# A change to a kernel

A Trainium2 kernel in raw Bass. Each change is traced through the code before it is run; then its result is given, and at the end why.

## The inputs

The reference program's inputs, by name, type and shape:

~~~text
L0_attn_a_x: float32 [4, 512, 128]
L0_attn_a_in_proj_w: float32 [256, 128]
L0_attn_a_conv_w: float32 [128, 8]
L0_attn_a_conv_b: float32 [128]
L0_attn_a_x_proj_w: float32 [40, 128]
L0_attn_a_dt_proj_w: float32 [128, 8]
L0_attn_a_dt_proj_b: float32 [128]
L0_attn_a_A_log: float32 [128, 16]
L0_attn_a_D_param: float32 [128]
L0_attn_a_out_proj_w: float32 [128, 128]
L0_attn_a_ln1_g: float32 [128]
L0_attn_a_ln1_b: float32 [128]
L0_attn_a_ln2_g: float32 [128]
L0_attn_a_ln2_b: float32 [128]
L0_attn_a_w1: float32 [512, 128]
L0_attn_a_b1: float32 [512]
L0_attn_a_w2: float32 [128, 512]
L0_attn_a_b2: float32 [128]
L0_attn_b_ln1_g: float32 [128]
L0_attn_b_ln1_b: float32 [128]
L0_attn_b_Wqkv: float32 [128, 384]
L0_attn_b_bqkv: float32 [384]
L0_attn_b_Wo: float32 [128, 128]
L0_attn_b_bo: float32 [128]
L0_attn_b_ln2_g: float32 [128]
L0_attn_b_ln2_b: float32 [128]
L0_attn_b_W1: float32 [128, 512]
L0_attn_b_b1: float32 [512]
L0_attn_b_W2: float32 [512, 128]
L0_attn_b_b2: float32 [128]
L0_ffn_gate_w: float32 [128, 24]
L0_ffn_gate_b: float32 [24]
L0_ffn_w1: float32 [24, 128, 512]
L0_ffn_b1: float32 [24, 512]
L0_ffn_w2: float32 [24, 512, 128]
L0_ffn_b2: float32 [24, 128]
~~~

## The kernel

This version passes the check below. Parts that the changes do not touch are left out, as marked.

~~~python
from contextlib import ExitStack
import numpy as np
import concourse.bass as bass
from concourse import mybir
P = 128
D = 128
NB = 4
T = 512
TT = T // P
NT = NB * TT
NS = 16
NCONV = 8
# ... lines 13 to 15 left out
NE = 24
TOPK = 2
SLOT_TILES = (NB * T * TOPK - NE) // P + NE
# ... lines 19 to 23 left out
LEAD = 4
# ... lines 25 to 27 left out
I32 = mybir.dt.int32
U32 = mybir.dt.uint32
# ... lines 30 to 32 left out
class Core:
    def __init__(self, nc, ctx, io):
        self.nc, self.ctx, self.io = nc, ctx, io
        self.retired = []
        self.bank = ctx.enter_context(nc.psum_tensor("bank", [P, 8, T], F32))
        self.X = self.sb("X", [P, NT, D])
        self.ident = self.sb("ident", [P, P])
        self.identb = self.sb("identb", [P, P], BF16)
        self.half = self.sb("half", [P, NT])
        self.ones_row = self.sb("ones_row", [1, P])
# ... lines 43 to 54 stand in the diff
    def sb(self, name, shape, dt=F32, ctx=None):
        return (ctx or self.ctx).enter_context(self.nc.sbuf_tensor(name, shape, dt))
    def sem(self, name, ctx=None):
        return (ctx or self.ctx).enter_context(self.nc.semaphore(name))
    def tiles(self, k):
        return self.bank[:, k, :].rearrange("p (t n) -> p t n", n=P)
class Stage:
    def __init__(self, core, tag):
        self.core, self.tag, self.ctx = core, tag, ExitStack()
        self.leading, self.sems = [], []
    def sb(self, name, shape, dt=F32):
        return self.core.sb(f"{self.tag}_{name}", shape, dt, self.ctx)
    def sem(self, name):
        s = self.core.sem(f"{self.tag}_{name}", self.ctx)
        self.sems.append(s)
        return s
    def lead(self, name):
        s = self.sem(name)
        self.leading.append(s)
        return s
# ... lines 75 to 79 left out
        self.core.retired = self.sems
class Norm:
    def __init__(self, st, name):
# ... lines 83 to 90 left out
        self.normed = st.sem(name + "_normed")
def apart(eng, core):
    eng.sem_inc(core.apart, 1)
def norm_vector(v, ln, src, dst):
    with v.Fori(0, NB) as b:
        for t in range(TT):
            v.bn_stats(row(ln.stats, b * TT + t), row(src, b * TT + t)).then_inc(ln.stats_done, 1)
    v.wait_ge(ln.stats_done, NT)
    for i in range(NT):
        v.bn_aggr(ln.mv[:, i, :], ln.stats[:, i, :]).then_inc(ln.mean_var_ready, 1)
    v.wait_ge(ln.mean_var_ready, NT)
    v.wait_ge(ln.rstd_ready, 1)
    for i in range(NT):
        v.tensor_scalar(dst[:, i, :], src[:, i, :], ln.mv[:, i, 0:1], ln.rs[:, i:i + 1],
                        ALU.subtract, ALU.mult).then_inc(ln.normed, 1)
def norm_pool(g, core, ln):
    g.wait_ge(ln.mean_var_ready, NT)
    g.tensor_scalar(ln.ve[:], ln.mv[:, :, 1], EPS, None, ALU.add).then_inc(ln.var_eps_ready, 1)
    g.wait_ge(ln.var_eps_ready, 1)
    g.tensor_tensor(ln.rs[:], ln.ve[:], core.half[:], ALU.pow).then_inc(ln.rstd_ready, 1)
def row(x, i):
    return x[:, bass.ds(i, 1), :].rearrange("p a n -> p (a n)")
def mamba(core):
    nc, io, bank, X = core.nc, core.io, core.bank, core.X
    st = Stage(core, "m")
# ... lines 116 to 142 left out
    token_major = lambda x: x.rearrange("p b (t d) -> p (b t) d", d=D)
    UN, UT = token_major(work[:, 0:NB, :]), work[:, NB:2 * NB, :]
    EXPV, RELU = work[:, 0:NB, :], work[:, NB:2 * NB, :]
    decay, h, c_sb, hc = (work[:, 2 * i:2 * i + 2, :] for i in range(4))
    YZ = work[:, 0:NB, :]
# ... lines 148 to 154 stand in the diff
    ln_x, ln_1, ln_2 = Norm(st, "ln_x"), Norm(st, "ln_1"), Norm(st, "ln_2")
    un_turned, uT_ready, xin_ready, z_ready = map(st.sem, ("un_turned", "uT_ready", "xin_ready", "z_ready"))
    xpad_ready, sz_ready, conv_ready, xc_ready = map(st.lead, ("xpad_ready", "sz_ready", "conv_ready", "xc_ready"))
    dt_ready, dt_copied, bc_ready, bc_split = map(st.lead, ("dt_ready", "dt_copied", "bc_ready", "bc_split"))
    split_step = st.sem("split_step")
    dpre_ready, abs_ready, exp_ready, relu_ready = map(st.lead, ("dpre_ready", "abs_ready", "exp_ready", "relu_ready"))
    onep_ready, lnv_ready, delta_step, dx_ready = map(st.sem, ("onep_ready", "lnv_ready", "delta_step", "dx_ready"))
    b_ready, c_ready, decay_ready, dbx_ready = map(st.lead, ("b_ready", "c_ready", "decay_ready", "dbx_ready"))
    h_ready, c_copied, hc_ready, hc_summed = map(st.lead, ("h_ready", "c_copied", "hc_ready", "hc_summed"))
    y_ready = st.sem("y_ready")
    yz_ready, proj_ready, xa_ready, xa_added = map(st.sem, ("yz_ready", "proj_ready", "xa_ready", "xa_added"))
    xa_turned, xaT_ready, h1_ready, h1_relu = map(st.lead, ("xa_turned", "xaT_ready", "h1_ready", "h1_relu"))
    ffn_ready, x_done, b2_added = st.lead("ffn_ready"), st.lead("x_done"), st.sem("b2_added")
    with st.ctx, nc.Block() as block:
        W_LOADS = 12
        @block.sync
        def _(sp):
            sp.dma_start(X[:], io["x"].rearrange("b (t p) d -> p (b t) d", p=P)).then_inc(x_in, 16)
            sp.dma_start(core.ident[:], io["ident"]).then_inc(core.consts_in, 16)
            sp.dma_start(pick_s[:], io["pick"]).then_inc(pick_in, 16)
            sp.dma_start(a_neg[:], io["a_log"]).then_inc(alog_in, 16)
            sp.dma_start(win[:], io["in_proj_t"]).then_inc(w_in, 16)
            sp.dma_start(convw[:], io["conv_w"]).then_inc(vec_in, 16)
            sp.dma_start(vec[:], io["vec_a"]).then_inc(vec_in, 16)
            sp.dma_start(wx[:, 0:RANK], io["x_proj_t"][:, 0:RANK]).then_inc(w_in, 16)
            for r in range(3):
                sp.dma_start(wx[:, RANK + 32 * r:RANK + 32 * r + 32],
                             io["x_proj_t"][:, RANK:RANK + 32]).then_inc(w_in, 16)
            sp.dma_start(wdt[:], io["dt_proj_t"]).then_inc(w_in, 16)
            sp.dma_start(wout[:], io["out_proj_t"]).then_inc(w_in, 16)
            sp.dma_start(w1[:], io["a_w1_t"]).then_inc(w_in, 16)
            sp.dma_start(b1[:], io["a_b1_t"]).then_inc(w_in, 16)
            sp.dma_start(w2[:], io["a_w2_t"].rearrange("(f p) n -> p f n", p=P)).then_inc(w_in, 16)
            sp.dma_start(b2[:], io["a_b2"].partition_broadcast(P)).then_inc(w_in, 16)
            sp.dma_start(core.identb[:], io["identb"]).then_inc(w_in, 16)
            for e in range(0, NE, LOAD_EXPERTS):
                sp.dma_start(core.w1all[:, e:e + LOAD_EXPERTS, :],
                             io["e_w1"][e:e + LOAD_EXPERTS].rearrange("e d f -> d e f")).then_inc(core.experts_in, 16)
# ... lines 193 to 208 stand in the diff
            g.wait_ge(ln_x.normed, NT)
            g.wait_ge(w_in, 16 * W_LOADS)
            g.tensor_tensor(X[:], X[:], b2[:].unsqueeze(1).to_broadcast([P, NT, D]), ALU.add).then_inc(b2_added, 1)
            with g.Fori(0, NS) as n:
                for b in range(NB):
# ... lines 214 to 217 left out
                    g.tensor_tensor(hc[:, b % 2, :], h[:, b % 2, :], c_sb[:, b % 2, :],
                                    ALU.mult).then_inc(hc_ready, 1)
            norm_pool(g, core, ln_2)
            g.wait_ge(b2_added, 1)
            for b in range(NB):
                g.tensor_tensor(X[:, b * TT:b * TT + TT, :], X[:, b * TT:b * TT + TT, :],
                                XA[:, b * TT:b * TT + TT, :], ALU.add).then_inc(xa_added, 1)
        @block.scalar
        def _(act):
# ... lines 227 to 260 left out
            with act.Fori(0, NS) as n:
                for b in range(NB):
# ... lines 263 to 265 left out
                    act.activation(decay[:, b % 2, :], DELTA[:, b, :], ACT.Exp,
                                   scale=a_neg[:, bass.ds(n, 1)]).then_inc(decay_ready, 1)
# ... lines 268 to 284 left out
        def _(v):
            v.wait_ge(core.consts_in, 16)
            v.wait_ge(vec_in, 32)
            for j in range(NCONV):
                v.tensor_scalar(taps[:, j, :], core.ident[:], convw[:, j:j + 1], None, ALU.mult).then_inc(taps_ready, 1)
            v.tensor_scalar(dskip[:], core.ident[:], vec[:, DSKIP:DSKIP + 1], None, ALU.mult).then_inc(taps_ready, 1)
# ... lines 291 to 293 left out
            v.wait_ge(ln_x.normed, NT)
            norm_vector(v, ln_1, X1, UN)
            def split(b):
# ... lines 297 to 309 left out
                v.tensor_scalar(RELU[:, b, :], bank[:, 6, :], vec[:, DTB:DTB + 1], 0.0,
                                ALU.add, ALU.max).then_inc(relu_ready, 1)
            v.wait_ge(pick_in, 16)
            v.tensor_copy(pick[:], pick_s[:].unsqueeze(2).to_broadcast([96, 32, P])).then_inc(pick_ready, 1)
# ... lines 314 to 316 left out
            v.tensor_scalar(a_neg[:], a_neg[:], -1.0, None, ALU.mult).then_inc(a_ready, 1)
            v.wait_ge(exp_ready, LEAD + 1)
            v.tensor_scalar(DX[:], EXPV, 1.0, None, ALU.add).then_inc(onep_ready, 1)
# ... lines 320 to 327 left out
            v.tensor_tensor(DELTA[:], DELTA[:], RELU, ALU.add).then_inc(delta_step, 1)
            v.wait_ge(delta_step, 3)
            v.wait_ge(xc_ready, LEAD + NB)
            v.tensor_tensor(DX[:], DELTA[:], XC[:], ALU.mult).then_inc(dx_ready, 1)
            v.wait_ge(dx_ready, 1)
            with v.Fori(0, NS) as n:
                for b in range(NB):
                    k = n * NB + b
                    v.wait_ge(b_ready, LEAD + k + 1)
                    v.tensor_tensor(bank[:, 4 + b % 2, :], bank[:, 4 + b % 2, :], DX[:, b, :],
                                    ALU.mult).then_inc(dbx_ready, 1)
# ... lines 339 to 341 left out
                    v.tensor_tensor_scan(h[:, b % 2, :], decay[:, b % 2, :], bank[:, 4 + b % 2, :],
                                         0.0, ALU.mult, ALU.add).then_inc(h_ready, 1)
            v.wait_ge(y_ready, 1)
            for b in range(NB):
                v.tensor_tensor(YZ[:, b, :], bank[:, b, :], SZ[:, b, :], ALU.mult).then_inc(yz_ready, 1)
            for b in range(NB):
                v.wait_ge(proj_ready, b + 1)
                v.tensor_tensor(XA[:, b * TT:b * TT + TT, :], core.tiles(4 + b), X1[:, b * TT:b * TT + TT, :],
                                ALU.add).then_inc(xa_ready, 1)
# ... lines 351 to 353 left out
            with v.Fori(0, NB // 2) as i:
                for p in range(2):
                    b = i * 2 + p
                    v.wait_ge(ffn_ready, LEAD + b + 1)
                    v.tensor_tensor(X[:, bass.ds(b * TT, TT), :], X[:, bass.ds(b * TT, TT), :], core.tiles(p),
                                    ALU.add).then_inc(x_done, 1)
            v.wait_ge(x_done, LEAD + NB)
        @block.tensor
        def _(pe):
            pe.wait_ge(w_in, 16 * W_LOADS)
            pe.wait_ge(core.consts_in, 16)
            for b in range(NB):
                pe.wait_ge(ln_1.normed, b * TT + TT)
# ... lines 367 to 369 left out
            def project(b):
                pe.wait_ge(uT_ready, b + 1)
                pe.wait_ge(xpad_ready, LEAD + b)
                pe.matmul(bank[:, 4, :], win[:, 0:D], UT[:, b, :], start=True, stop=True).then_inc(xin_ready, 1)
                pe.wait_ge(sz_ready, LEAD + b)
                pe.matmul(bank[:, 5, :], win[:, D:2 * D], UT[:, b, :], start=True, stop=True).then_inc(z_ready, 1)
            def convolve(b):
                pe.wait_ge(xpad_ready, LEAD + b + 1)
                pe.wait_ge(xc_ready, LEAD + b)
                for j in range(NCONV):
                    mm = pe.matmul(bank[:, 0, :], taps[:, j, :], xpad[:, j:j + T],
                                   start=(j == 0), stop=(j == NCONV - 1))
                mm.then_inc(conv_ready, 1)
# ... lines 383 to 428 left out
            for b in range(2, NB):
                pe.wait_ge(hc_ready, LEAD + NS * NB - NB + b + 1)
                mm = pe.matmul(bank[:, b, :], core.ident[:], hc[:, b % 2, :],
                               start=False, stop=True, skip_group_check=True)
            mm.then_inc(y_ready, 1)
            for b in range(NB):
                pe.wait_ge(yz_ready, b + 1)
                for t in range(TT):
                    mm = pe.matmul(core.tiles(4 + b)[:, t, :], YZ[:, b, t * P:t * P + P], wout[:], start=True, stop=True)
                mm.then_inc(proj_ready, 1)
            for b in range(NB):
                pe.wait_ge(ln_2.normed, b * TT + TT)
# ... lines 441 to 449 left out
            def feed_forward(b, p):
                pe.wait_ge(h1_relu, LEAD + FB * b + FB)
                pe.wait_ge(x_done, LEAD + b - 1)
                for t in range(TT):
                    for f in range(FB):
                        mm = pe.matmul(core.tiles(p)[:, t, :], hT[p][:, f, t * P:t * P + P], w2[:, f, :],
                                       start=(f == 0), stop=(f == FB - 1))
                mm.then_inc(ffn_ready, 1)
# ... lines 458 to 462 left out
                    hidden(i * 2 + p)
                    feed_forward(i * 2 + p - 1, 1 - p)
            feed_forward(NB - 1, 1)
# ... lines 466 to 472 stand in the diff
    b2all = st.sb("b2all", [P, NE, D])
    iota_e = st.sb("iota_e", [P, NE, NT])
    thresh = st.sb("thresh", [P, NE, NT])
    reset = st.sb("reset", [P, NE * NT])
    iota_j = st.sb("iota_j", [1, SLOT_TILES, NE])
    below = st.sb("below", [P, P], BF16)
    onesb = st.sb("onesb", [P, P], BF16)
    XF = st.sb("XF", [P, NT, D])
    score = st.sb("score", [P, NT, NE])
    best = st.sb("best", [P, NT, 8])
    best_at = st.sb("best_at", [P, NT, 8], U32)
    value = st.sb("value", [P, NT, TOPK])
    expert = st.sb("expert", [P, NT, TOPK])
    chosen = [st.sb(f"chosen{k}", [P, NE, NT]) for k in range(TOPK)]
# ... lines 487 to 489 left out
    before = st.sb("before", [P, NE * NT], BF16)
    total = st.sb("total", [P, NE], BF16)
    filled = st.sb("filled", [P, NE, NT])
    ntile = st.sb("ntile", [P, NE])
    tile_end = st.sb("tile_end", [P, NE])
    tile_start = st.sb("tile_start", [P, NE])
# ... lines 496 to 502 stand in the diff
    gdiff = st.sb("gdiff", [P, NT])
    gexp = st.sb("gexp", [P, NT])
    gsum = st.sb("gsum", [P, NT])
    gate = st.sb("gate", [P, TOPK, NT])
    xs = st.sb("xs", [P, 4, D])
    xsT = st.sb("xsT", [P, 2, P])
    w1b = st.sb("w1b", [P, 4, FF])
    b1b = st.sb("b1b", [P, 4, FB])
    b2b = st.sb("b2b", [P, 4, D])
    hid = st.sb("hid", [P, 2, FB * P])
# ... lines 513 to 532 stand in the diff
            step(j, j)
        with eng.Fori(1, SLOT_TILES // 4 - 1) as i:
            for q in range(4):
                step(i * 4 + q, q, loop=True)
        for j in range(SLOT_TILES - 4, STEPS):
            step(j, j % 4)
    def has(j, lag, loop):
        return loop or 0 <= j - lag < SLOT_TILES
    with st.ctx, core.nc.Block() as block:
        @block.sync
        def _(sp):
            sp.dma_start(gate_w[:], io["gate_w"]).then_inc(gate_in, 16)
            sp.dma_start(gate_b[:], io["gate_b"].partition_broadcast(P)).then_inc(gate_in, 16)
            for dst, name in ((iota_e, "iota_e"), (thresh, "thresh"), (iota_j, "iota_j")):
                n = dst.shape[0]
                sp.dma_start(dst[:].rearrange("p a b -> p (a b)"), io[name].partition_broadcast(n)).then_inc(tables_in, 16)
            sp.dma_start(reset[:], io["reset"].partition_broadcast(P)).then_inc(tables_in, 16)
            sp.dma_start(below[:], io["below"]).then_inc(tables_in, 16)
# ... lines 551 to 590 stand in the diff
                act.wait_ge(turned, b + 1)
                act.activation(xT[:, b, :], bank[:, b, :], ACT.Identity).then_inc(xT_ready, 1)
            act.wait_ge(gdiff_ready, 1)
            act.activation(gexp[:], gdiff[:], ACT.Exp).then_inc(gexp_ready, 1)
            act.preload_act_table(ACT.Gelu)
            def step(j, q, loop=False):
                if has(j, 1, loop):
                    m, mq = j - 1, (q + 3) % 4
                    act.wait_ge(b1_ready, LEAD + m + 1)
                    act.wait_ge(mm2_done, LEAD + m - 1)
                    act.wait_ge(mm1_done, LEAD + m + 1)
                    for f in range(FB):
                        ins = act.activation(hid[:, mq % 2, f * P:f * P + P], core.tiles(2 + mq % 2)[:, f, :],
                                             ACT.Gelu, bias=b1b[:, mq, f:f + 1])
                    ins.then_inc(gelu_done, 1)
            steps(act, step)
        @block.vector
        def _(v):
# ... lines 609 to 611 left out
            norm_vector(v, ln, X, XF)
            v.wait_ge(score_ready, 1)
            v.tensor_tensor(score[:], bank[:, 4, 0:NT * NE].rearrange("p (t e) -> p t e", e=NE),
                            gate_b[:].unsqueeze(1).to_broadcast([P, NT, NE]), ALU.add).then_inc(score_biased, 1)
# ... lines 616 to 619 left out
            for i in range(NT):
                v.max_index(best_at[:, i, :], best[:, i, :], score[:, i, :]).then_inc(best_at_ready, 1)
            v.wait_ge(best_at_ready, NT)
# ... lines 623 to 629 stand in the diff
                ins.then_inc(route_step, 1)
                v.wait_ge(route_step, done[0])
            v.tensor_tensor(gdiff[:], value[:, :, 1], value[:, :, 0], ALU.subtract).then_inc(gdiff_ready, 1)
            for k in range(TOPK):
                ins = v.tensor_tensor(chosen[k][:], iota_e[:],
                                      expert[:, :, k].unsqueeze(1).to_broadcast([P, NE, NT]), ALU.is_equal)
            then(ins)
            flat = lambda x: x[:].rearrange("p e t -> p (e t)")
            then(v.tensor_tensor(member[:], flat(chosen[0]), flat(chosen[1]), ALU.add))
            v.tensor_copy(memberb[:], member[:])
            then(v.tensor_tensor_scan(upto[:], reset[:], member[:], 0.0, ALU.mult, ALU.add))
            v.tensor_copy(total[:], upto[:].rearrange("p (e t) -> p e t", t=NT)[:, :, NT - 1])
            v.tensor_tensor(before[:], upto[:], member[:], ALU.subtract).then_inc(members_ready, 1)
            v.wait_ge(rank_ready, 1)
            then(v.tensor_tensor(filled[:], bank[:, 3, 0:NE].unsqueeze(2).to_broadcast([P, NE, NT]), thresh[:],
                                 ALU.is_gt))
            then(v.tensor_reduce(ntile[:], filled[:], AX_X, ALU.add))
            then(v.tensor_tensor_scan(tile_end[:], ones_e[:], ntile[:], 0.0, ALU.mult, ALU.add))
            then(v.tensor_tensor(tile_start[:], tile_end[:], ntile[:], ALU.subtract))
            then(v.scalar_tensor_tensor(out=place[:], in0=tile_start[:].unsqueeze(2).to_broadcast([P, NE, NT]),
                                        scalar=float(P), in1=bank[:, 2, 0:NE * NT].rearrange("p (e t) -> p e t", t=NT),
                                        op0=ALU.mult, op1=ALU.add))
# ... lines 652 to 662 stand in the diff
            then(v.reciprocal(gate[:, 0, :], gsum[:]))
            then(v.tensor_tensor(gate[:, 1, :], gexp[:], gate[:, 0, :], ALU.mult))
            v.tensor_tensor(X[:], X[:], XF[:], ALU.add).then_inc(skip_added, 1)
            v.wait_ge(bias_in, 32)
            v.wait_ge(core.experts_in, 16 * 2 * (NE // LOAD_EXPERTS))
            def step(j, q, loop=False):
                if has(j, 0, loop):
                    e = v.value_load(owner[0:1, bass.ds(j, 1)], min_val=0, max_val=NE - 1)
                    v.wait_ge(mm1_done, LEAD + j - 3)
                    v.wait_ge(gelu_done, LEAD + j - 3)
                    if loop or j >= 4:
                        v.wait_ge(y_ready, LEAD + j - 3)
                    apart(v, core)
                    v.tensor_copy(w1b[:, q, :], row(core.w1all, e)).then_inc(w1_ready, 1)
                    v.tensor_copy(b1b[:, q, :], row(b1all, e)).then_inc(b1_ready, 1)
                    v.tensor_copy(b2b[:, q, :], row(b2all, e)).then_inc(b2_ready, 1)
                    v.wait_ge(slot_turned, LEAD + j + 1)
                    v.tensor_copy(xsT[:, q % 2, :], core.tiles(q % 2)[:, 0, :]).then_inc(xsT_ready, 1)
                if has(j, 3, loop):
# ... lines 682 to 688 stand in the diff
            steps(v, step)
            v.wait_ge(skip_added, 1)
            def second(i):
                v.wait_ge(first_added, i + 1)
# ... lines 693 to 699 stand in the diff
                    second(i - 1)
            second(NT - 1)
            v.wait_ge(second_added, NT)
        @block.tensor
        def _(pe):
            pe.wait_ge(gate_in, 32)
            for b in range(NB):
                pe.wait_ge(ln.normed, b * TT + TT)
                for t in range(TT):
                    tr = pe.transpose(core.tiles(b)[:, t, :], XF[:, b * TT + t, :], core.ident[:])
                tr.then_inc(turned, 1)
            for b in range(NB):
                pe.wait_ge(xT_ready, b + 1)
                for t in range(TT):
                    i = b * TT + t
# ... lines 715 to 731 stand in the diff
                    m, mq = j - 1, (q + 3) % 4
                    pe.wait_ge(w1_ready, LEAD + m + 1)
                    pe.wait_ge(xsT_ready, LEAD + m + 1)
                    pe.wait_ge(gelu_done, LEAD + m - 1)
                    for f in range(FB):
                        mm = pe.matmul(core.tiles(2 + mq % 2)[:, f, :], w1b[:, mq, f * P:f * P + P],
                                       xsT[:, mq % 2, :], start=True, stop=True)
                    mm.then_inc(mm1_done, 1)
                if has(j, 2, loop):
                    m, mq = j - 2, (q + 2) % 4
                    e = pe.value_load(owner[0:1, bass.ds(m, 1)], min_val=0, max_val=NE - 1)
                    pe.wait_ge(y_ready, LEAD + m - 1)
                    pe.wait_ge(gelu_done, LEAD + m + 1)
                    for f in range(FB):
                        mm = pe.matmul(core.tiles(4 + mq % 2)[:, 0, :], hid[:, mq % 2, f * P:f * P + P],
                                       core.w2all[:, bass.ds(e, 1), f, :].rearrange("p a n -> p (a n)"), start=(f == 0), stop=(f == FB - 1))
                    mm.then_inc(mm2_done, 1)
            steps(pe, step)
def attention(core):
    nc, io, bank, X = core.nc, core.io, core.bank, core.X
    st = Stage(core, "t")
    UNITS = NB * NH // 4
    ROWS = 6 * HD
    MID = 32
# ... lines 756 to 798 left out
    part = [[[parts[p][:, 3 * x + i, :] for i in range(3)] for x in range(2)] for p in range(2)]
    w_in, tables_in = st.sem("w_in"), st.sem("tables_in")
# ... lines 801 to 815 left out
    at_turned, aT_ready, proj_ready, xa_ready, xa_added = map(st.sem, ("at_turned", "aT_ready", "proj_ready", "xa_ready", "xa_added"))
    xa_turned, xaT_ready, h1_ready, h1_gelu = map(st.lead, ("xa_turned", "xaT_ready", "h1_ready", "h1_gelu"))
    ffn_ready, x_done, bias_added = st.lead("ffn_ready"), st.lead("x_done"), st.sem("bias_added")
# ... lines 819 to 823 left out
        step(0, 0, 0, True, first=True)
# ... lines 825 to 832 left out
    with st.ctx, nc.Block() as block:
        @block.sync
        def _(sp):
            for dst, name in ((vec, "vec_b"), (wqkv, "wqkv"), (rot, "rot"), (cos, "cos"), (sin, "sin"), (wo, "wo"),
                              (w1, "b_w1"), (b1, "b_b1_t"), (identb, "identb"),
                              (hide_k, "hide_k"), (hide_q, "hide_q"), (spread, "spread")):
                sp.dma_start(dst[:], io[name]).then_inc(w_in, 16)
            for dst, name in ((bv, "bv"), (bo, "bo"), (b2, "b_b2")):
                sp.dma_start(dst[:], io[name].partition_broadcast(P)).then_inc(w_in, 16)
            sp.dma_start(w2[:], io["b_w2"].rearrange("(f p) n -> p f n", p=P)).then_inc(w_in, 16)
            def keep(b, p):
                for x, pairs in ((0, Q_PARTS), (1, K_PARTS)):
                    sp.wait_ge(part_ready[x], b + 1)
                    for r, i in enumerate(pairs):
                        sp.dma_start(stacks[x, bass.ds(b, 1), :, r * HD:r * HD + HD, :].rearrange("a h d n -> (a h) d n"),
                                     part[p][x][i]).then_inc(part_out[x], 16)
            flat = stacks.rearrange("x b h r n -> x (b h) r n")
            def load(u, p):
                for x, S in ((0, QS), (1, KS)):
                    src = flat[x, bass.ds(u * 4, 4)].rearrange("(a s) r n -> a r s n", a=2)
                    for a in range(2):
                        sp.dma_start(S[p][64 * a:64 * a + ROWS, :, :], src[a]).then_inc(unit_in[p], 16)
# ... lines 855 to 909 left out
        def _(act):
# ... lines 911 to 939 left out
            def step(u, i, p, more, first=False):
                for j in range(4):
                    if j == 3 and more:
                        prepare(u + 1, i, 1 - p)
                    act.wait_ge(sa_ready, LEAD + 4 * u + j + 1)
                    act.wait_ge(pa_used, LEAD + 4 * u + j - 1)
                    act.activation(pa[:, j % 2, :], bank[:, 2 + 2 * (j % 2):4 + 2 * (j % 2), :].rearrange("p a n -> p (a n)"),
                                   ACT.Exp, scale=SCALE).then_inc(pa_ready, 1)
                    if j % 2:
                        act.wait_ge(sb_ready, LEAD + 2 * u + j // 2 + 1)
                        act.wait_ge(pb_used, LEAD + 2 * u + j // 2 - 1)
                        act.activation(pb[:, j // 2, :], bank[:, 6, :], ACT.Exp, scale=SCALE).then_inc(pb_ready, 1)
# ... lines 952 to 973 left out
        def _(v):
# ... lines 975 to 1023 left out
            def step(u, i, p, more, first=False):
                if more:
                    prepare(u + 1, i, 1 - p)
                if not first:
                    normalise(u - 1)
                v.wait_ge(pb_used, LEAD + 2 * u + 2)
                v.tensor_copy(oT[:], bank[:, 7, :]).then_inc(oT_ready, 1)
# ... lines 1031 to 1048 left out
        def _(pe):
# ... lines 1050 to 1056 left out
            for b in range(NB):
# ... lines 1058 to 1062 left out
                for t in range(TT):
                    mm = pe.matmul(core.tiles(6)[:, t, :], uT[b % 2][:, t * P:t * P + P], wqkv[:, 2 * D:],
# ... lines 1065 to 1074 left out
            def peaks(u, p, turns):
                for n in turns:
# ... lines 1077 to 1084 left out
                    for i, j in enumerate(js):
# ... lines 1086 to 1089 left out
                        mm = pe.matmul(o[:, qt * P:], identb[:], hide_k[:], start=False, stop=True, skip_group_check=True)
                    mm.then_inc(peak_scored, 1)
            def turn_peaks(u, p):
                pe.wait_ge(peak_whole, LEAD + u + 1)
                apart(pe, core)
                for t in range(TT):
                    mm = pe.transpose(bank[0:MID + 4, 1, t * P:t * P + P], peak[p][:, t, :], core.ident[:])
                mm.then_inc(peak_turned, 1)
# ... lines 1098 to 1101 left out
            def scores(u, p, j):
# ... lines 1103 to 1105 left out
                for kt, o in ((0, bank[:, first, :]), (1, bank[:, first + 1, 0:3 * P]), (3, bank[:, first + 1, 3 * P:])):
# ... lines 1107 to 1109 left out
                    mm = pe.matmul(o[:, 0:P], identb[:], hide_q[:], start=False, stop=True, skip_group_check=True)
                mm.then_inc(sa_ready, 1)
# ... lines 1112 to 1117 left out
                mm = pe.matmul(o[:, 0:P], identb[:], hide_q[:], start=False, stop=True, skip_group_check=True)
                if j % 2:
                    mm.then_inc(sb_ready, 1)
            def outputs(u, p, j, tiles):
                if 0 in tiles:
                    pe.wait_ge(pa_ready, LEAD + 4 * u + j + 1)
                for kt in tiles:
                    at_col = (0, T, None, T + 3 * P)[kt]
                    mm = pe.matmul(bank[32 * j:32 * j + 32, 7, kt * P:], va[p][:, kt, j, :],
                                   pa[:, j % 2, at_col:at_col + T - kt * P], start=(kt == 0), stop=False,
                                   skip_group_check=True)
                if 3 in tiles:
                    mm.then_inc(pa_used, 1)
            def last_outputs(u, p, s):
                pe.wait_ge(pb_ready, LEAD + 2 * u + s + 1)
                for a in range(2):
                    j = 2 * s + a
                    mm = pe.matmul(bank[32 * j:32 * j + 32, 7, 2 * P:], va[p][:, 2, j, :],
                                   pb[:, s, 2 * P * a:2 * P * a + 2 * P], start=False, stop=True, skip_group_check=True)
                mm.then_inc(pb_used, 1)
            def turn_output(u):
                pe.wait_ge(oT_ready, LEAD + u + 1)
                for t in range(TT):
                    mm = pe.transpose(core.tiles(0)[:, t, :], oT[:, t * P:t * P + P], core.ident[:])
                mm.then_inc(oT_turned, 1)
            def step(u, i, p, more, first=False):
                pe.wait_ge(low_ready, LEAD + u + 1)
                pe.wait_ge(va_ready, LEAD + u + 1)
                if more:
                    pe.wait_ge(unit_in[1 - p], 64 * (i + 1 + p))
                def peak_turns(k):
                    if more:
                        peaks(u + 1, 1 - p, range(2 * k, 2 * k + 2))
                peak_turns(0)
                scores(u, p, 0)
                peak_turns(1)
                scores(u, p, 1)
                peak_turns(2)
                pe.wait_ge(oT_ready, LEAD + u)
                outputs(u, p, 0, (0,))
                peak_turns(3)
                outputs(u, p, 0, (1, 3))
                peak_turns(4)
                scores(u, p, 2)
                outputs(u, p, 1, (0,))
                peak_turns(5)
                outputs(u, p, 1, (1, 3))
                scores(u, p, 3)
                last_outputs(u, p, 0)
                if more:
                    turn_peaks(u + 1, 1 - p)
                if not first:
                    turn_output(u - 1)
                outputs(u, p, 2, (0, 1, 3))
                outputs(u, p, 3, (0, 1, 3))
                last_outputs(u, p, 1)
# ... lines 1174 to 1180 left out
            for b in range(NB):
                pe.wait_ge(aT_ready, b + 1)
                for t in range(TT):
                    mm = pe.matmul(core.tiles(4 + b)[:, t, :], aT[b % 2][:, t * P:t * P + P], wo[:], start=True, stop=True)
                mm.then_inc(proj_ready, 1)
            for b in range(NB):
                pe.wait_ge(ln_2.normed, b * TT + TT)
# ... lines 1188 to 1196 left out
            def feed_forward(b, p):
                pe.wait_ge(h1_gelu, LEAD + FB * b + FB)
                pe.wait_ge(x_done, LEAD + b - 1)
                for t in range(TT):
                    for f in range(FB):
                        mm = pe.matmul(core.tiles(p)[:, t, :], hT[p][:, f, t * P:t * P + P], w2[:, f, :],
                                       start=(f == 0), stop=(f == FB - 1))
                mm.then_inc(ffn_ready, 1)
# ... lines 1205 to 1214 left out
        core = Core(nc, ctx, io)
# ... lines 1216 to 1225 left out
def constants():
# ... lines 1227 to 1235 left out
    later = np.triu(np.full((P, P), FAR, np.float32), 1)
    eye = np.eye(P, dtype=np.float32)
    spread = np.zeros((P, 4, P), np.float32)
    for j in range(4):
        spread[[j, 32 + j], j, :] = 1.0
    return dict(cos=np.cos(angle), sin=np.sin(angle), rot=np.kron(np.eye(NH, dtype=np.float32), swap),
                hide_k=later.astype(bf16), hide_q=later.T.astype(bf16),
                spread=spread.astype(bf16), ident=eye, identb=eye.astype(bf16),
                pick=np.tile(np.eye(32, dtype=np.float32), (3, 1)),
# ... lines 1245 to 1250 stand in the diff
    a = {k: np.asarray(v) for k, v in i.items()}
    A, B, E = "L0_attn_a_", "L0_attn_b_", "L0_ffn_"
    col = lambda x: x.reshape(-1, P).T
    return dict(
        x=a[A + "x"], in_proj_t=a[A + "in_proj_w"].T, conv_w=a[A + "conv_w"],
        vec_a=np.stack([a[A + n] for n in ("ln1_g", "ln1_b", "conv_b", "dt_proj_b", "D_param", "ln2_g", "ln2_b")], 1),
# ... lines 1257 to 1259 left out
        vec_b=np.stack([a[B + n] for n in ("ln1_g", "ln1_b", "ln2_g", "ln2_b")] +
# ... lines 1261 to 1266 left out
def kernel(**inputs):
# ... lines 1268 to 1271 left out
    io = {k: nc.dram_tensor(f"in_{k}", v.shape, mybir.dt.from_np(v.dtype), kind="ExternalInput").ap()
# ... lines 1273 to 1277 left out
~~~

## The check

Each version is built for the chip and then run in the instruction-level simulator with its race detector on. The run must end, and the outputs must be finite and agree with the reference within bounds. A version can fail by a data race, a semaphore race, a deadlock, NaN or inf, wrong values, a read of memory that it has not written, or a refusal by the build. The simulator fills memory that was never written with NaN and refuses most reads of bytes that still belong to an earlier tile.

## Change 1, to the kernel above

~~~diff
--- before.py
+++ after.py
@@ -43,12 +43,11 @@
         self.w1all = self.sb("w1all", [P, NE, FF])
         self.w2all = self.sb("w2all", [P, NE, FB, D])
         self.experts_in = self.sem("experts_in")
-        self.slots_in = nc.dram_tensor("slots_in", (SLOT_TILES * P, D), F32).ap()
-        self.slots_out = nc.dram_tensor("slots_out", (SLOT_TILES * P, D), F32).ap()
-        self.slots_zeroed = self.sem("slots_zeroed")
+        self.rows = nc.dram_tensor("rows", (NT * P, D), F32).ap()
+        self.results = nc.dram_tensor("results", ((TOPK * NT + SLOT_TILES) * P, D), F32).ap()
         self.consts_in = self.sem("consts_in")
-        self.scattered = self.sem("scattered")
-        self.gathered = [self.sem(f"gathered{i}") for i in range(NT)]
+        self.slot_in = [self.sem(f"slot_in{q}") for q in range(4)]
+        self.y_out = [self.sem(f"y_out{q}") for q in range(4)]
         self.consts_set = self.sem("consts_set")
         self.apart = self.sem("apart")
         self.identb_set = self.sem("identb_set")
@@ -148,7 +147,6 @@
     hT = [work[:, FB * p:FB * p + FB, :] for p in range(2)]
     XA, UN2, UT2 = token_major(DELTA[:]), token_major(DX[:]), XC
     x_in, w_in, vec_in, alog_in, pick_in = map(st.sem, ("x_in", "w_in", "vec_in", "alog_in", "pick_in"))
-    zeros, zeros_set = st.sb("zeros", [P, D]), st.sem("zeros_set")
     edge_set = st.sem("edge_set")
     a_exp, a_ready = st.sem("a_exp"), st.sem("a_ready")
     taps_ready, pick_ready = st.sem("taps_ready"), st.sem("pick_ready")
@@ -193,16 +191,12 @@
                 sp.dma_start(core.w2all[:, e:e + LOAD_EXPERTS, :, :].rearrange("p e k n -> p (e k) n"),
                              io["e_w2"][e:e + LOAD_EXPERTS].rearrange("e (k p) n -> p (e k) n", p=P))\
                     .then_inc(core.experts_in, 16)
-            sp.wait_ge(zeros_set, 1)
-            sp.dma_start(core.slots_in.rearrange("(j p) d -> p j d", p=P),
-                         zeros[:].unsqueeze(1).to_broadcast([P, SLOT_TILES, D])).then_inc(core.slots_zeroed, 16)
         @block.gpsimd
         def _(g):
             st.set_leads(g)
             g.memset(core.half[:], -0.5).then_inc(core.consts_set, 1)
             g.memset(core.ones_row[:], 1.0).then_inc(core.consts_set, 1)
             g.memset(xpad[:, 0:NCONV - 1], 0.0).then_inc(edge_set, 1)
-            g.memset(zeros[:], 0.0).then_inc(zeros_set, 1)
             g.wait_ge(core.consts_set, 2)
             norm_pool(g, core, ln_x)
             norm_pool(g, core, ln_1)
@@ -466,7 +460,8 @@
 def moe(core, layer):
     io, bank, X = core.io, core.bank, core.X
     st = Stage(core, f"e{layer}")
-    scattered, gathered = core.scattered, core.gathered
+    slot_in, y_out = core.slot_in, core.y_out
+    counted = 16 * SLOT_TILES // 4 * (layer - 1)
     gate_w = st.sb("gate_w", [P, NE])
     gate_b = st.sb("gate_b", [P, NE])
     b1all = st.sb("b1all", [P, NE, FB])
@@ -496,7 +491,15 @@
     place = st.sb("place", [P, NE, NT])
     placed = st.sb("placed", [P, NE, NT])
     slotf = st.sb("slotf", [P, TOPK, NT])
-    slot = st.sb("slot", [P, TOPK, NT], I32)
+    quotient, rounded, slot_tile, slot_row = (st.sb(n, [P, TOPK, NT]) for n in ("quotient", "rounded", "slot_tile", "slot_row"))
+    iota_p = st.sb("iota_p", [P, P], BF16)
+    iota_s = st.sb("iota_s", [P, SLOT_TILES], BF16)
+    number = st.sb("number", [P, TOPK * NT], BF16)
+    partition = st.sb("partition", [P, 1])
+    spare = st.sb("spare", [P, SLOT_TILES])
+    on_tile = st.sb("on_tile", [P, TOPK * NT, SLOT_TILES], BF16)
+    row_at, empty_at, wrap, token_at = (st.sb(n, [P, SLOT_TILES]) for n in ("row_at", "empty_at", "wrap", "token_at"))
+    to_row, from_token = st.sb("to_row", [P, SLOT_TILES], I32), st.sb("from_token", [P, SLOT_TILES], I32)
     past = st.sb("past", [1, SLOT_TILES, NE])
     ownerf = st.sb("ownerf", [1, SLOT_TILES])
     owner = st.sb("owner", [1, SLOT_TILES], I32)
@@ -513,20 +516,26 @@
     ysb = st.sb("ysb", [P, 4, D])
     back = [st.sb(f"back{k}", [P, NT, D]) for k in range(TOPK)]
     xT = back[0][:].rearrange("p (b t) d -> p b (t d)", t=TT)
+    halves = lambda x: x[:].rearrange("p t d -> p (t d)").bitcast(BF16)
+    on_row = [halves(back[1])[:, k * NT * P:(k + 1) * NT * P].rearrange("p (t r) -> p t r", r=P) for k in range(TOPK)]
+    whose = halves(back[0])[:, 0:TOPK * NT * 2 * SLOT_TILES].rearrange("p (i a j) -> p i a j", a=2, j=SLOT_TILES)
     gate_in, bias_in, tables_in = map(st.sem, ("gate_in", "bias_in", "tables_in"))
     ln = Norm(st, "ln")
     turned, xT_ready, score_ready, score_biased = map(st.sem, ("turned", "xT_ready", "score_ready", "score_biased"))
     best_ready, best_at_ready, best_kept = map(st.sem, ("best_ready", "best_at_ready", "best_kept"))
-    route_step, rank_ready, slot_ready, owner_ready = map(st.sem, ("route_step", "rank_ready", "slot_ready", "owner_ready"))
+    route_step, rank_ready, owner_ready = map(st.sem, ("route_step", "rank_ready", "owner_ready"))
     members_ready = st.sem("members_ready")
     gdiff_ready, gexp_ready = st.sem("gdiff_ready"), st.sem("gexp_ready")
-    slot_in = [st.sem(f"slot_in{q}") for q in range(4)]
+    split_done, on_row_ready, whose_ready = st.sem("split_done"), st.sem("on_row_ready"), st.sem("whose_ready")
+    inverted, tables_ready, rows_out = st.sem("inverted"), st.sem("tables_ready"), st.sem("rows_out")
+    back_in = [st.sem(f"back_in{b}") for b in range(NB)]
     slot_turned, xsT_ready, w1_ready, b1_ready = map(st.lead, ("slot_turned", "xsT_ready", "w1_ready", "b1_ready"))
     b2_ready, mm1_done, gelu_done = map(st.lead, ("b2_ready", "mm1_done", "gelu_done"))
     mm2_done, y_ready = map(st.lead, ("mm2_done", "y_ready"))
-    y_out = [st.lead(f"y_out{q}") for q in range(4)]
     ones_e, ones_set = st.sb("ones_e", [P, NE]), st.sem("ones_set")
     skip_added, first_added, second_added = map(st.sem, ("skip_added", "first_added", "second_added"))
+    TABLES = 11
+    WHOLE = 1.5 * 2 ** 23
     STEPS = SLOT_TILES + 3
     def steps(eng, step):
         for j in range(4):
@@ -551,40 +560,50 @@
             sp.dma_start(onesb[:], io["onesb"]).then_inc(tables_in, 16)
             sp.dma_start(b1all[:].rearrange("p e k -> p (e k)"), io["e_b1_t"]).then_inc(bias_in, 16)
             sp.dma_start(b2all[:].rearrange("p e n -> p (e n)"), io["e_b2"].partition_broadcast(P)).then_inc(bias_in, 16)
-            sp.wait_ge(scattered, 16 * NT * TOPK * layer)
-            def load(j, q):
-                sp.dma_start(xs[:, q, :], core.slots_in[bass.ds(j * P, P), :]).then_inc(slot_in[q], 16)
-            for j in range(4):
-                load(j, j)
-            def step(j, q, loop=False):
-                if loop or (4 <= j + 2 < SLOT_TILES):
-                    sp.wait_ge(slot_turned, LEAD + j - 1)
-                    load(j + 2, (q + 2) % 4)
-                if has(j, 3, loop):
-                    sp.wait_ge(y_ready, LEAD + j - 2)
-                    sp.dma_start(core.slots_out[bass.ds((j - 3) * P, P), :], ysb[:, (q + 1) % 4, :])\
-                        .then_inc(y_out[(q + 1) % 4], 16)
-            steps(sp, step)
+            for dst, name in ((spare, "spare"), (partition, "partition")):
+                sp.dma_start(dst[:], io[name]).then_inc(tables_in, 16)
+            for dst, name in ((iota_p, "iota_p"), (iota_s, "iota_s"), (number, "number")):
+                sp.dma_start(dst[:], io[name].partition_broadcast(P)).then_inc(tables_in, 16)
+            rows = core.rows.rearrange("(t p) d -> p t d", p=P)
+            for b in range(NB):
+                sp.wait_ge(ln.normed, b * TT + TT)
+                sp.dma_start(rows[:, b * TT:b * TT + TT, :], XF[:, b * TT:b * TT + TT, :]).then_inc(rows_out, 16)
             for q in range(4):
-                sp.wait_ge(y_out[q], LEAD + 16 * SLOT_TILES // 4)
+                sp.wait_ge(y_out[q], counted + 16 * SLOT_TILES // 4)
+            results = core.results.rearrange("(t p) d -> p t d", p=P)
+            for b in range(NB):
+                for k in range(TOPK):
+                    sp.dma_start(back[k][:, b * TT:b * TT + TT, :],
+                                 results[:, k * NT + b * TT:k * NT + b * TT + TT, :]).then_inc(back_in[b], 16)
         @block.gpsimd
         def _(g):
             st.set_leads(g)
             norm_pool(g, core, ln)
-            g.wait_ge(ln.normed, NT)
-            g.wait_ge(core.slots_zeroed, 16)
-            g.wait_ge(slot_ready, 1)
-            for i in range(NT):
-                for k in range(TOPK):
-                    g.indirect_dma_start(core.slots_in, bass.IndirectOffsetOnAxis(slot[:, k, i:i + 1].bitcast(U32), 0),
-                                         XF[:, i, :], None).then_inc(scattered, 16)
-            for q in range(4):
-                g.wait_ge(y_out[q], LEAD + 16 * SLOT_TILES // 4)
-            for i in range(NT):
-                for k in range(TOPK):
-                    g.indirect_dma_start(back[k][:, i, :], None, core.slots_out,
-                                         bass.IndirectOffsetOnAxis(slot[:, k, i:i + 1].bitcast(U32), 0))\
-                        .then_inc(gathered[i], 16)
+            g.wait_ge(tables_in, 16 * TABLES)
+            g.wait_ge(split_done, 1)
+            g.tensor_tensor(on_row[1], iota_p[:].unsqueeze(1).to_broadcast([P, NT, P]),
+                            slot_row[:, 1, :].unsqueeze(2).to_broadcast([P, NT, P]), ALU.is_equal).then_inc(on_row_ready, 1)
+            g.wait_ge(rows_out, 16 * NB)
+            g.wait_ge(tables_ready, 2)
+            def load(j, q):
+                g.indirect_dma_start(xs[:, q, :], None, core.rows,
+                                     bass.IndirectOffsetOnAxis(from_token[:, bass.ds(j, 1)].bitcast(U32), 0))\
+                    .then_inc(slot_in[q], 16)
+            for j in range(3):
+                load(j, j)
+            def step(j, q, loop=False):
+                if loop or (j + 3 < SLOT_TILES):
+                    if loop or j >= 1:
+                        g.wait_ge(slot_turned, LEAD + j)
+                        apart(g, core)
+                    load(j + 3, (q + 3) % 4)
+                if has(j, 3, loop):
+                    m, mq = j - 3, (q + 1) % 4
+                    g.wait_ge(y_ready, LEAD + m + 1)
+                    apart(g, core)
+                    g.indirect_dma_start(core.results, bass.IndirectOffsetOnAxis(to_row[:, bass.ds(m, 1)].bitcast(U32), 0),
+                                         ysb[:, mq, :], None).then_inc(y_out[mq], 16)
+            steps(g, step)
         @block.scalar
         def _(act):
             for b in range(NB):
@@ -623,7 +642,7 @@
             v.tensor_copy(value[:], best[:, :, 0:TOPK]).then_inc(best_kept, 1)
             v.tensor_copy(expert[:], best_at[:, :, 0:TOPK]).then_inc(best_kept, 1)
             v.wait_ge(best_kept, 2)
-            v.wait_ge(tables_in, 16 * 6)
+            v.wait_ge(tables_in, 16 * TABLES)
             done = [0]
             def then(ins):
                 done[0] += 1
@@ -652,11 +671,36 @@
             for k in range(TOPK):
                 then(v.tensor_tensor(placed[:], place[:], chosen[k][:], ALU.mult))
                 then(v.tensor_reduce(slotf[:, k, :], placed[:].rearrange("p e t -> p t e"), AX_X, ALU.add))
-            v.tensor_copy(slot[:], slotf[:]).then_inc(slot_ready, 1)
+            then(v.tensor_scalar(quotient[:], slotf[:], 1.0 / P, -(P - 1) / 2 / P, ALU.mult, ALU.add))
+            then(v.tensor_scalar(rounded[:], quotient[:], WHOLE, None, ALU.add))
+            then(v.tensor_scalar(slot_tile[:], rounded[:], -WHOLE, None, ALU.add))
+            v.scalar_tensor_tensor(out=slot_row[:], in0=slot_tile[:], scalar=-float(P), in1=slotf[:],
+                                   op0=ALU.mult, op1=ALU.add).then_inc(split_done, 1)
+            flat_kt = lambda x: x[:].rearrange("p k t -> p (k t)")
+            then(v.tensor_tensor(on_tile[:], iota_s[:].unsqueeze(1).to_broadcast([P, TOPK * NT, SLOT_TILES]),
+                                 flat_kt(slot_tile).unsqueeze(2).to_broadcast([P, TOPK * NT, SLOT_TILES]), ALU.is_equal))
+            v.tensor_tensor(whose[:, :, 0, :], on_tile[:], number[:].unsqueeze(2).to_broadcast([P, TOPK * NT, SLOT_TILES]),
+                            ALU.mult).then_inc(whose_ready, 1)
+            v.tensor_scalar(whose[:, :, 1, :], on_tile[:], partition[:], None, ALU.mult).then_inc(whose_ready, 1)
+            v.wait_ge(split_done, 1)
+            v.tensor_tensor(on_row[0], iota_p[:].unsqueeze(1).to_broadcast([P, NT, P]),
+                            slot_row[:, 0, :].unsqueeze(2).to_broadcast([P, NT, P]), ALU.is_equal).then_inc(on_row_ready, 1)
             then(v.tensor_tensor(past[:], tile_end[0:1, :].unsqueeze(1).to_broadcast([1, SLOT_TILES, NE]), iota_j[:],
                                  ALU.is_le))
             then(v.tensor_reduce(ownerf[:], past[:], AX_X, ALU.add))
             v.tensor_scalar(owner[:], ownerf[:], float(NE - 1), None, ALU.min).then_inc(owner_ready, 1)
+            v.wait_ge(inverted, 1)
+            num, part = bank[:, 2, 0:SLOT_TILES], bank[:, 2, SLOT_TILES:2 * SLOT_TILES]
+            v.scalar_tensor_tensor(out=empty_at[:], in0=num, scalar=0.0, in1=spare[:], op0=ALU.is_equal, op1=ALU.mult)\
+                .then_inc(route_step, 1)
+            v.tensor_scalar(wrap[:], num, float(NT), -float(NT * P), ALU.is_gt, ALU.mult).then_inc(route_step, 1)
+            v.tensor_scalar(token_at[:], num, float(P), -float(P), ALU.mult, ALU.add).then_inc(route_step, 1)
+            done[0] += 3
+            v.wait_ge(route_step, done[0])
+            then(v.tensor_tensor(row_at[:], token_at[:], part, ALU.add))
+            v.tensor_tensor(to_row[:], row_at[:], empty_at[:], ALU.add).then_inc(tables_ready, 1)
+            then(v.tensor_tensor(token_at[:], row_at[:], wrap[:], ALU.add))
+            v.tensor_scalar(from_token[:], token_at[:], 0.0, None, ALU.max).then_inc(tables_ready, 1)
             v.wait_ge(owner_ready, 1)
             v.wait_ge(gexp_ready, 1)
             then(v.tensor_scalar(gsum[:], gexp[:], 1.0, None, ALU.add))
@@ -682,7 +726,7 @@
                     m, mq = j - 3, (q + 1) % 4
                     v.wait_ge(b2_ready, LEAD + m + 1)
                     if loop or m >= 4:
-                        v.wait_ge(y_out[mq], LEAD + ((m - mq) * 4 if loop else (m // 4) * 16))
+                        v.wait_ge(y_out[mq], counted + ((m - mq) * 4 if loop else (m // 4) * 16))
                     v.wait_ge(mm2_done, LEAD + m + 1)
                     v.tensor_tensor(ysb[:, mq, :], core.tiles(4 + mq % 2)[:, 0, :], b2b[:, mq, :],
                                     ALU.add).then_inc(y_ready, 1)
@@ -693,7 +737,7 @@
                 v.scalar_tensor_tensor(out=X[:, i, :], in0=back[1][:, i, :], scalar=gate[:, 1, i:i + 1],
                                        in1=X[:, i, :], op0=ALU.mult, op1=ALU.add).then_inc(second_added, 1)
             for i in range(NT):
-                v.wait_ge(gathered[i], 16 * TOPK * layer)
+                v.wait_ge(back_in[i // TT], 16 * TOPK)
                 v.scalar_tensor_tensor(out=X[:, i, :], in0=back[0][:, i, :], scalar=gate[:, 0, i:i + 1],
                                        in1=X[:, i, :], op0=ALU.mult, op1=ALU.add).then_inc(first_added, 1)
                 if i >= 1:
@@ -715,17 +759,26 @@
                     mm = pe.matmul(bank[:, 4, i * NE:i * NE + NE], xT[:, b, t * P:t * P + P], gate_w[:],
                                    start=True, stop=True)
             mm.then_inc(score_ready, 1)
-            pe.wait_ge(tables_in, 16 * 6)
+            pe.wait_ge(tables_in, 16 * TABLES)
             pe.wait_ge(members_ready, 1)
             pe.matmul(bank[:, 2, 0:NE * NT], below[:], memberb[:], start=True, stop=False)
             pe.matmul(bank[:, 2, 0:NE * NT], onesb[:], before[:], start=False, stop=True)
             pe.matmul(bank[:, 3, 0:NE], onesb[:], total[:], start=True, stop=True).then_inc(rank_ready, 1)
+            pe.wait_ge(split_done, 1)
+            pe.wait_ge(whose_ready, 2)
+            pe.wait_ge(on_row_ready, 2)
+            for k in range(TOPK):
+                for i in range(NT):
+                    mm = pe.matmul(bank[:, 2, 0:2 * SLOT_TILES], on_row[k][:, i, :],
+                                   whose[:, k * NT + i, :, :].rearrange("p a j -> p (a j)"),
+                                   start=(k == 0 and i == 0), stop=(k == TOPK - 1 and i == NT - 1))
+            mm.then_inc(inverted, 1)
             pe.wait_ge(owner_ready, 1)
             pe.wait_ge(core.experts_in, 16 * 2 * (NE // LOAD_EXPERTS))
-            pe.wait_ge(slot_ready, 1)
+            pe.wait_ge(tables_ready, 2)
             def step(j, q, loop=False):
                 if has(j, 0, loop):
-                    pe.wait_ge(slot_in[q], ((j - q) * 4 if loop else (j // 4) * 16) + 16)
+                    pe.wait_ge(slot_in[q], counted + ((j - q) * 4 if loop else (j // 4) * 16) + 16)
                     pe.wait_ge(xsT_ready, LEAD + j - 1)
                     pe.transpose(core.tiles(q % 2)[:, 0, :], xs[:, q, :], core.ident[:]).then_inc(slot_turned, 1)
                 if has(j, 1, loop):
@@ -1245,6 +1298,9 @@
                 iota_e=line(grid + np.arange(NE)[:, None]), thresh=line(grid + P * np.arange(NT)),
                 reset=line(grid + (np.arange(NT) > 0)),
                 iota_j=line(np.zeros((SLOT_TILES, NE)) + np.arange(SLOT_TILES)[:, None]),
+                iota_p=np.arange(P).astype(bf16), iota_s=np.arange(SLOT_TILES).astype(bf16),
+                number=(1 + np.arange(TOPK * NT)).astype(bf16), partition=np.arange(P, dtype=np.float32)[:, None],
+                spare=(P * (TOPK * NT + 1 + np.arange(SLOT_TILES))[None, :] + np.arange(P)[:, None]).astype(np.float32),
                 below=np.triu(np.ones((P, P)), 1).astype(bf16),
                 onesb=np.ones((P, P), bf16))
 def layout(i):
~~~

### Trace

1. The hunks in order.
 - Core: DRAM `slots_in`/`slots_out` become `rows` (2048 x 128) and `results`. `slots_zeroed`, `scattered` and 16 `gathered` semaphores go. `slot_in[4]` and `y_out[4]` move to the core.
 - Mamba (three hunks): `zeros`, `zeros_set` and the zeroing DMA go.
 - moe head: `counted` is added.
 - moe tables: `slot` goes; split, one-hot and index tables come.
 - Aliases: `on_row` over `back[1]`, `whose` over `back[0]`; new semaphores; `TABLES = 11`.
 - sync: five table loads, four `rows` stores, eight `back` loads. gpsimd: `on_row[1]`, a gather per slot tile into `xs`, a scatter per slot tile from `ysb`.
 - vector: slot split, one-hots, decode, new `y_out` and `back_in` waits. tensor: 32 matmuls into bank 2, new waits.
 - Constants: `iota_p`, `iota_s`, `number`, `partition`, `spare`.

2. SLOT_TILES. The printed formula gives 4072 // 128 + 24 = 55. The passing code waits for `16 * SLOT_TILES // 4` on all four semaphores and continues with `step(j, j % 4)`, so a left-out line among 19 to 23 must round to a multiple of four, 56. `counted` is then 0 for layer 1 and 224 for layer 2. The old `16 * NT * TOPK * layer` on a core semaphore shows that layers count from 1.

3. Table counts. Earlier loads: `iota_e`, `thresh`, `iota_j`, `reset`, `below`, `onesb` = 6; new: `spare`, `partition`, `iota_p`, `iota_s`, `number` = 5. Total 11, and all three waiters use `16 * TABLES`, the full count. The loads are issued before any wait on sync. All five names are in the constants.

4. Split arithmetic. `quotient` = slot/128 - 63.5/128. Row 0 gives tile - 0.496, row 127 gives tile + 0.496. Adding 1.5 * 2^23 rounds in fp32, where the spacing is 1, and the sum is stored before the subtraction, so `slot_tile` is exact. `slot_row` = slot - 128 * tile. Each link is waited through `then`; `slot_row` is waited through `split_done` by vector, gpsimd and tensor. Tiles reach 55, rows 127, `number` 32: all exact in bf16.

5. Do the aliases fit and are they free? `back[0]` has 2048 fp32 = 4096 bf16; `whose` uses 32 * 2 * 56 = 3584. `on_row` uses 2 * 2048 = 4096 in `back[1]`. `xT` shares `back[0]`: tensor reads it before `score_ready`, and vector passed `v.wait_ge(score_ready, 1)` long before writing `whose`. Scalar's writes to `xT` precede those reads through `xT_ready`. Vector and gpsimd write disjoint halves of `back[1]`.

6. Inversion. Tensor waits `split_done` 1, `whose_ready` 2, `on_row_ready` 2 (one from vector, one from gpsimd). Operands are bf16 [128,128] and [128,112]; the output is fp32 in one bank, `start` only on the first of 32, as the Trainium skill's PSUM page requires of an accumulation group. Each (row, tile) receives at most one term. Bank 2's old ranks were read for `place`, which `then` finished before `split_done`. Closed.

7. Decode. Vector waits `inverted`. `num` and `part` lie in PSUM, but each instruction takes only one PSUM tensor (`num` with `spare`, `part` with `token_at`). Three increments, `done[0] += 3`, one wait: consistent.
 - Taken slot k=1, t=5: num = 22, row_at = 21 * 128 + p, wrap = -2048, token = 5 * 128 + p. This matches `rows` viewed as `(t p) d`.
 - Empty slot: row_at = -128, spare = 128 * (33 + j) + p, result row = 128 * (32 + j) + p; the largest is 128 * 87 + 127 = 11263 of 11264 rows. from_token is max(-128, 0) = 0.
 - `token_at` is rewritten only after the `row_at` instruction was waited, and read after its own `then`. Bank 2 is next written by the first expert layer, behind `pe.wait_ge(tables_ready, 2)`, after every decode read.

8. `rows`. Sync stores each block after `ln.normed` reaches b * TT + TT; gpsimd waits the full 64 on `rows_out` before any gather. All 2048 rows are written, so no gather meets NaN. Layer 2's stores follow layer 1's gathers, which tensor has waited for through `slot_in`.

9. Gather pipeline. Loads 0, 1, 2 go first. Step 0 loads 3 into fresh slot 3. Step 1 loads 4 into slot 0 after `slot_turned` LEAD+1, so transpose 0 is done. Middle, j = 20: load 23 into slot 3 after transposes 0 to 19, the last user being 19. j = 52 loads 55; later steps load none. Tensor's wait at j = 4 is counted + 32, at j = 55 counted + 224. Can two loads share a semaphore in flight? Load j+3 follows tensor's transpose of j-1, which waited for the whole increment, so no.

10. Scatter pipeline. Step 3 scatters m = 0 from slot 0 after `y_ready` LEAD+1. In the loop, j = 4 to 51 gives m = 1 to 48; the tail j = 52 to 58 gives 49 to 55. Vector reuses `ysb` at m = 4 after counted + 16, which only scatter 0 can supply, as scatter 4 needs `y_ready` of m = 4. At m = 1 the wait is `counted` + 0, met at once on a fresh slot. `y_out` no longer receives LEAD and all its waits drop it. Scatters target unique rows, so overlap in flight does no harm.

11. Does the gpsimd order deadlock? At step j it needs transpose j-1, then y of j-3. Vector's y of j-3 needs transpose j, whose load was issued at step j-3. Vector's wait for scatter j-7 concerns step j-4 of gpsimd. Everything points backwards, so no cycle.

12. Return. Sync waits all four `y_out` for counted + 224 (14 each), then loads `back`. Rows 0 to 4095 of `results` each get one token-choice pair; spare rows are never read. The old aliases in `back` are dead: vector passed `inverted` before any `y_ready`, which precedes `y_out`. Each `back_in[b]` gets two DMAs and is awaited at 32; `second(i)` runs after the same block's wait. `XF` is only read by the stores.

13. Operands. Gpsimd touches only SBUF in `on_row[1]`. DMAs touch SBUF and DRAM only. Pointer scalar `partition` is [P, 1]. The width-changing `bitcast(BF16)` and a register-held column for the index are forms new to the printed lines; the Trainium skill does not say how the builder treats them, and no printed line speaks against them. Space grows by about 6 KB per partition in this stage (3584 of it `on_tile`); the total needs left-out constants. Semaphores fall in number.

14. Weighing. No fault was found. The riskiest new access is the `back` load over bytes that held `whose` and `on_row`, closed by `sp.wait_ge(y_out[q], counted + 16 * SLOT_TILES // 4)`. The remaining risk is a builder refusal of a new operand form or space. The forecast is a pass.

Verdict before the run: it passes the check (chance of passing: 83 in 100).

### Result

The version was refused by the build.

~~~text
AssertionError: tensor_tensor on nc.gpsimd: is_equal with in0 dt.bfloat16, in1 dt.float32 and out dt.bfloat16 has no Pool-engine datapath: with a floating-point out the Pool engine runs only pow, or add, subtract and mult on floating-point inputs (neuron-cc: NCC_IBIR766 "the Pool engine only supports pow/add/subtract/mult for float TensorTensor", or NCC_IXCG966 / NCC_IXCG083 when in0 is a 32- or 64-bit integer); use nc.vector.tensor_tensor
  line 1331, in kernel: build(nc, io, out)
  line 1270, in build: moe(core, 1)
  line 578, in moe: @block.gpsimd
  line 584, in _: g.tensor_tensor(on_row[1], iota_p[:].unsqueeze(1).to_broadcast([P, NT, P]),
~~~

## Trying a fix

The message refuses the gpsimd `g.tensor_tensor(on_row[1], ..., ALU.is_equal)`. Its in0 is `iota_p`, BF16; its in1 is `slot_row`, float32; its out is the BF16 view of `back[1]`. With a floating-point out, the Pool engine runs only pow, or add, subtract and mult on floating-point inputs. The change put this one-hot comparison on that engine; the printed `norm_pool` and mamba Pool calls use permitted operations. One repair is to build `on_row[1]` on an engine whose `tensor_tensor` has is_equal and still bring `on_row_ready` to 2. The vector engine already makes `on_row[0]` after waiting for the tables and `split_done`, so looping there over both choices supplies both halves and both increments. Pool then needs neither the table wait nor the split wait.

~~~diff
--- before.py
+++ after.py
@@ -580,8 +580,4 @@
             st.set_leads(g)
             norm_pool(g, core, ln)
-            g.wait_ge(tables_in, 16 * TABLES)
-            g.wait_ge(split_done, 1)
-            g.tensor_tensor(on_row[1], iota_p[:].unsqueeze(1).to_broadcast([P, NT, P]),
-                            slot_row[:, 1, :].unsqueeze(2).to_broadcast([P, NT, P]), ALU.is_equal).then_inc(on_row_ready, 1)
             g.wait_ge(rows_out, 16 * NB)
             g.wait_ge(tables_ready, 2)
@@ -684,6 +680,7 @@
             v.tensor_scalar(whose[:, :, 1, :], on_tile[:], partition[:], None, ALU.mult).then_inc(whose_ready, 1)
             v.wait_ge(split_done, 1)
-            v.tensor_tensor(on_row[0], iota_p[:].unsqueeze(1).to_broadcast([P, NT, P]),
-                            slot_row[:, 0, :].unsqueeze(2).to_broadcast([P, NT, P]), ALU.is_equal).then_inc(on_row_ready, 1)
+            for k in range(TOPK):
+                v.tensor_tensor(on_row[k], iota_p[:].unsqueeze(1).to_broadcast([P, NT, P]),
+                                slot_row[:, k, :].unsqueeze(2).to_broadcast([P, NT, P]), ALU.is_equal).then_inc(on_row_ready, 1)
             then(v.tensor_tensor(past[:], tile_end[0:1, :].unsqueeze(1).to_broadcast([1, SLOT_TILES, NE]), iota_j[:],
                                  ALU.is_le))
~~~

The refused instruction leaves Pool, and its copy has the operand types of the neighbouring vector comparison. Vector has passed `tables_in` and `split_done`, writes disjoint halves of `back[1]`, and raises `on_row_ready` twice, so the tensor wait for 2 still closes. Pool's gathers remain behind `rows_out` and `tables_ready`. No space is added. The build stopped early, so the register-held index column or the bitcast views may still hide a second fault. Chance of passing: 77 in 100.

The patched version was refused by the build.

~~~text
AssertionError: assertion failed: matches!(offset_elem, ArgumentEnum::PhysicalAccessPattern(_) |
ArgumentEnum::BassSymbolicTensorAccessPattern(_))
  line 602, in _: steps(g, step)
  line 545, in steps: step(i * 4 + q, q, loop=True)
  line 595, in step: load(j + 3, (q + 3) % 4)
  line 585, in load: g.indirect_dma_start(xs[:, q, :], None, core.rows,
~~~

### A second try, on top of the first

The first fault is gone: the is_equal refusal no longer appears, and another that it hid now shows. The build asserts that `offset_elem` is a `PhysicalAccessPattern` or a `BassSymbolicTensorAccessPattern`. The trace goes through `step(i * 4 + q, q, loop=True)` to `load(j + 3, (q + 3) % 4)`, where `from_token[:, bass.ds(j, 1)]` has a register-held column. The three first loads and `step(0)` to `step(3)`, with the scatter of tile 0, take Python integers and were built before it. The scatter's `to_row[:, bass.ds(m, 1)]` would break the same rule in the loop. A repair has to give both index operands fixed addresses. Unrolling only the gpsimd steps in Python does that without a staging tile, and keeps every wait and increment at the same count.

~~~diff
--- before.py
+++ after.py
@@ -600,5 +600,6 @@
                     g.indirect_dma_start(core.results, bass.IndirectOffsetOnAxis(to_row[:, bass.ds(m, 1)].bitcast(U32), 0),
                                          ysb[:, mq, :], None).then_inc(y_out[mq], 16)
-            steps(g, step)
+            for j in range(STEPS):
+                step(j, j % 4)
         @block.scalar
         def _(act):
~~~

With integer `j`, every gather and scatter takes the form that steps 0 to 3 already built. The guard `j + 3 < SLOT_TILES` ends the loads, and `has` bounds the scatters, so each tile is moved once and the other engines' loops meet the same semaphore counts. No SBUF is added, only instructions. The tensor and vector blocks and the race detector's view of many indirect DMAs are still untested. Chance of passing: 77 in 100.

The patched version passed the check.

The run confirms both refusals are gone and the patched version passes the check; it was not run on a chip. The patch cures the faults: vector builds both halves of `on_row`, and the index columns have fixed addresses. It gives up the split of the one-hot work between Pool and vector, and the compact Pool loop. No run tested dropping Pool's `tables_in` and `split_done` waits by itself.

## Why change 1 failed

The first rule comes from the message: with a floating-point output, a Pool `tensor_tensor` is limited to a short list of operations, and equality is not in it. Before the change the printed comparisons of the routing stood on vector, and the printed Pool `tensor_tensor` calls had only operations of that list.

The first refusal hid a second one. The column of indices given to an indirect DMA may not be chosen by a loop register; the builder wants an access pattern of one of the two kinds that its assertion names. The message does not name the loop register: that part follows from the integer columns, which built in the first steps and throughout the passing version. Before the change these columns came from `slot[:, k, i:i + 1]` with Python integers, which kept the rule. The `bitcast(U32)` on the index was there already and stays in the patched version, so it is not at fault by itself; no run tried a register-held column without it.

On a chip. The build refuses this version, so no program exists and nothing reaches a chip.

The trace in hindsight. Step 13 went wrong. It closed `on_row[1]` with "Gpsimd touches only SBUF in `on_row[1]`", which tests the memory and never the operation or the dtypes. Step 6 had already counted that instruction as a producer of `on_row_ready` without asking whether Pool can run it.

The printed code gave a warning. The kernel's other printed Pool `tensor_tensor` calls use only `ALU.pow`, `ALU.add` and `ALU.mult`; every other printed `is_equal`, `is_gt` and `is_le` stands on vector.

Steps 13 and 14 named new operand forms as a risk, and the register-held index column was indeed the second fault. Step 9 traced the loads of the middle loop by their counts alone. The printed code held a warning here too: the old indirect DMAs stood in Python loops, while the old register-held `bass.ds(j * P, P)` belonged to a plain DMA. The other form of step 13, `bitcast(BF16)`, was accepted, and the space fitted: both are in the patched version.

The growth figure in step 13 holds: `on_tile` 3584 bytes, the fp32 and I32 tables of 56 columns 7 x 224 bytes, and the smaller ones come to about 6.1 KB, less 128 for `slot`, which agrees with "about 6 KB". Step 1 miscounts the mamba hunks: the diff has two, not three, which has no bearing on either fault. The words "`XF` is only read by the stores" in step 12 hold only in the sense that the stores do not write it: tensor's transposes and vector's addition before `skip_added` read `XF` too.

To carry over. When a change puts an elementwise instruction on the Pool engine, check its ALU operation and its dtypes as well as its memory: the message allows a `tensor_tensor` with floating-point output only `pow`, or add, subtract and mult on floating-point inputs. When it puts an indirect DMA into a register loop, check that the index column does not depend on the loop register.
